# A change to a kernel

A Trainium2 kernel in raw Bass. Each change is traced through the code before it is run; then its result is given, and at the end why.

## The inputs

From the reference program:

~~~python
kernel_name = 'mk_adj_resnorm_d4_adj_64_d46c98'
~~~

The reference program's inputs, by name, type and shape:

~~~text
x: float32 [3327, 64]
adj: float32 [3327, 3327]
L0_gnn_W: float32 [64, 128]
L1_gnn_weight: float32 [64, 64]
L1_gnn_bias: float32 [64]
L2_gnn_W: float32 [128, 64]
L2_gnn_b: float32 [64]
L3_gnn_weight: float32 [64, 64]
L3_gnn_bias: float32 [64]
~~~

## The kernel

This version passes the check below. Parts that the changes do not touch are left out, as marked.

~~~python
import concourse.bass as bass
from concourse import mybir
from contextlib import ExitStack
import numpy as np
P = 128
N = 3327
NT = (N + P - 1) // P
NPAD = NT * P
C = 64
CA = C + 1
CW = 4
W = CW * P
CHUNKS = [(t, min(CW, NT - t)) for t in range(0, NT, CW)]
NC = len(CHUNKS)
NQ = NT // 2
SPLIT = 3
MAX_NEIGH = 100
LN_EPS = 1e-5
MIN_NORM = 1e-15
TANH_CLIP = 1.0 - 1e-05
LN_FLOOR = 1e-18
OFF_ID, OFF_TRI = 0, P
(OFF_W0X, OFF_W0N, OFF_W2X, OFF_W2N, OFF_B1, OFF_B2, OFF_B3, OFF_W1, OFF_W3,
 NPAR) = (2 * P + i * C for i in range(10))
KG = C + 2
DVE_Q = (3, 7, 11)
POOL_Q = tuple(q for q in range(NQ) if q not in DVE_Q)
RING = 8
MK = 5
MR = 2 * MK
WR = 4
def adj_resnorm_program(nc, adjT, xin, xTin, params, out):
    f32, bf16 = mybir.dt.float32, mybir.dt.bfloat16
    u8, i16 = mybir.dt.uint8, mybir.dt.int16
    ALU, ACT, AX = mybir.AluOpType, mybir.ActivationFunctionType, mybir.AxisListType.X
    PAIRS = [(A, J, min(nt, J - I0 + 1), min(nt, J - I0)) for A, (I0, nt) in enumerate(CHUNKS) for J in range(I0, NT)]
    NP_ = len(PAIRS)
    FIRST = [min(k for k, p in enumerate(PAIRS) if p[0] == A) for A in range(NC)]
    LAST = [max(k for k, p in enumerate(PAIRS) if p[0] == A) for A in range(NC)]
    MIRRORS = [sum(1 for p in PAIRS[:k + 1] if p[3]) for k in range(NP_)]
    FLUSH = [(A, max(t, I0 + 1), min(t + CW, NT)) for A, (I0, _) in enumerate(CHUNKS) for t in range(I0, NT, CW)]
    FLUSH_AT = [max(k for k, p in enumerate(PAIRS) if p[0] == A and p[1] < hi) for A, lo, hi in FLUSH]
    FLUSH_OF = {(p[0], p[1]): min(f for f in range(len(FLUSH)) if FLUSH_AT[f] >= k) for k, p in enumerate(PAIRS)}
    SIDE = [(FLUSH_AT[f] + 4, 0, f) for f in range(len(FLUSH))]
    for A in range(NC):
# ... lines 46 to 50 left out
    LOOP = NP_ + 3
    def side_work(s, steps):
        for turn, step, c in SIDE:
            if step in steps and (turn == s or (s == LOOP - 1 and turn > s)):
                steps[step](c)
    LOADS = [("c", c, q) for c in range(NC) for q in range(NQ)]
# ... lines 57 to 64 left out
    HUSE = [("m", 0), ("m", 1)]
# ... lines 66 to 69 left out
    HB = {use: 6 + i % 2 for i, use in enumerate(HUSE)}
    ctx = ExitStack()
    with ctx:
        def sb(name, shape, dt=f32):
            return ctx.enter_context(nc.sbuf_tensor(name, shape, dt))
        def sem(name):
            return ctx.enter_context(nc.semaphore(name))
        def wait(eng, s, v):
            if v > 0:
                eng.wait_ge(s, v)
        par = sb("par", [P, NPAR])
        XA = sb("XA", [P, NT, CA])
        XB = sb("XB", [P, NT, CA])
        w8 = sb("w8", [P, NT, NPAD], u8)
        ring = sb("ring", [P, RING, 2 * W])
        gramM = sb("gramM", [KG, NPAD])
        gramX = sb("gramX", [KG, 2, 2, W])
        mirror = sb("mirror", [P, NPAD])
        scratch = sb("scratch", [P, 15, W])
        pb = sb("pb", [P, 2 * CW * C + 2 * CW * KG + CW * CA])
        tri = sb("tri", [P, P], bf16)
        neg = sb("neg", [P, P], bf16)
        s3 = (mirror[:, 0:NT * SPLIT * C // 2].bitcast(bf16)
              .rearrange("p (t s c) -> p t s c", s=SPLIT, c=C))
        small = sb("small", [P, 16, NT])
        cst = sb("cst", [P, 4])
        one = cst[:, 3:4]
        PS = ctx.enter_context(nc.psum_tensor("PS", [P, 8, W], f32))
        ident = par[:, OFF_ID:OFF_ID + P]
        b_all = lambda off, nt: par[:, off:off + C].unsqueeze(1).to_broadcast([P, nt, C])
        deg, dcl, rdeg0, rdeg2, x2, Bv, coef, Bc, n2, nrm, mean, var, std, rstd, sdot, Av = (
            small[:, i, :] for i in range(16))
# ... lines 102 to 105 left out
        lmb = [scratch[:, i, :] for i in (7, 8)]
        hb = [scratch[:, i, :] for i in (9, 10)]
        kdb = [scratch[:, i, :] for i in (11, 12)]
        ktb = [scratch[:, i, :] for i in (13, 14)]
        maskb = [scratch[:, i, :].bitcast(bf16).rearrange("p (j w) -> p j w", j=2) for i in (0, 1, 2, 11, 12)]
        runb = [scratch[:, (3, 4, 5, 6, 13)[i // 2], (i % 2) * W // 2:(i % 2 + 1) * W // 2].bitcast(bf16) for i in range(MR)]
        sum_pool = scratch[:, 7:9, :].rearrange("p a w -> p (a w)")
        sum_dve = scratch[:, 9:11, :].rearrange("p a w -> p (a w)")
        WB = NT * P // 2
        wide = [scratch[:, :, :].rearrange("p a w -> p (a w)")[:, i * WB:(i + 1) * WB].bitcast(i16)
                .rearrange("p (j w) -> p j w", j=NT) for i in range(WR)]
        widebf = [scratch[:, :, :].rearrange("p a w -> p (a w)")[:, i * WB:(i + 1) * WB].bitcast(bf16)
                  .rearrange("p (j w) -> p j w", j=NT) for i in range(WR)]
        accT = mirror[:, NPAD - W:NPAD]
        yb = pb[:, 0:CW * C].rearrange("p (t c) -> p t c", c=C)
        sq = pb[:, CW * C:2 * CW * C].rearrange("p (t c) -> p t c", c=C)
        rf = pb[:, 2 * CW * C:2 * CW * C + 2 * CW * KG].rearrange("p (t a c) -> p t a c", a=2, c=KG)
        pv = pb[:, 2 * CW * C + 2 * CW * KG:].rearrange("p (t c) -> p t c", c=CA)
        sqall = scratch[:, :, :].rearrange("p a w -> p (a w)")[:, 0:NT * C].rearrange("p (t c) -> p t c", c=C)
        s_par, s_x, s_xTin, s_out = sem("s_par"), sem("s_x"), sem("s_xTin"), sem("s_out")
        s_ld = [sem(f"s_ld{i}") for i in range(RING)]
        s_cst = sem("s_cst")
        s_dve = sem("s_dve")
        s_mask, s_run, s_w8, s_cnt, s_sumd, s_sump, s_sum, s_xT2, s_xT2c = (
            sem("s_" + n) for n in ("mask", "run", "w8", "cnt", "sumd", "sump", "sum", "xT2", "xT2c"))
        S_ = {st: {n: sem(f"{n}{st}") for n in ("grp", "accT", "z", "var", "std", "new", "xT", "xTc",
                                                 "sup")} for st in (0, 2)}
        s_d2, s_D, s_relu, s_v, s_r, s_a, s_l, s_L, s_h, s_hT, s_kd, s_kt, s_agg = (
            sem("q_" + n) for n in ("d2", "D", "relu", "v", "r", "a", "l", "L", "h", "hT", "kd", "kt", "agg"))
        s_mT, s_mc, s_rf, s_t, s_lv, s_go1, s_fl = (sem("q_" + n) for n in ("mT", "mc", "rf", "t", "lv", "go1", "fl"))
        s_pacc, s_prow, s_pagg, s_pT, s_pTc, s_pz, s_pzr, s_n2, s_nrm, s_th, s_v1, s_sd1, s_x1 = (
            sem("p_" + n) for n in ("acc", "row", "agg", "T", "Tc", "z", "zr", "n2", "nrm", "th", "var", "std", "x1"))
        s_wdv, s_wac, s_l3, s_y3, s_v3, s_sd3, s_o3 = (sem("t_" + n) for n in ("wdv", "wac", "l3", "y", "var", "std", "o"))
        block = ctx.enter_context(nc.Block())
        def bc(ap, nt, c=C):
            return ap.unsqueeze(2).to_broadcast([P, nt, c])
        slot = lambda n: ring[:, n % RING, :]
        WACT = [I for I in range(NT) if I % 3 == 2]
        WDVE = [I for I in range(NT) if I % 3 != 2]
        G3 = CHUNKS
        def summed(g):
            c, q = divmod(g, NQ)
            if q in POOL_Q:
                return s_sump, c * (len(POOL_Q) - 1) + max(POOL_Q.index(q), 1)
            return s_sumd, c * len(DVE_Q) + DVE_Q.index(q) + 1
        @block.sync
        def _(sp):
            sp.dma_start(XA[:, :, 0:C], xin).then_inc(s_x, 16)
            sp.dma_start(par[:, :], params).then_inc(s_par, 16)
            for n, (kind, k, q) in enumerate(LOADS):
                if n == RING:
                    sp.dma_start(gramM[0:C, :], xTin).then_inc(s_xTin, 16)
                m = n - RING
                if m >= 0:
                    mk, mi, mq = LOADS[m]
                    if mk == "p":
                        wait(sp, s_kd, mi + 1)
                        wait(sp, s_kt, MIRRORS[mi])
                    elif m < L1_BASE:
                        wait(sp, s_mask, m + 1)
                        wait(sp, S_[0]["grp"], m + 1)
                        wait(sp, *summed(m))
                    else:
                        wait(sp, S_[2]["grp"], m - L2_BASE + 1)
                if kind == "c":
                    I0, nt = CHUNKS[k]
                    J0 = NT - 2 - 2 * q
                    dst = slot(n).rearrange("p (j w) -> p j w", j=2)[:, :, 0:nt * P]
                    src = adjT[J0 * P:(J0 + 2) * P, I0 * P:(I0 + nt) * P].rearrange("(j p) w -> p j w", p=P)
                    sp.dma_start(dst, src).then_inc(s_ld[n % RING], 16)
                else:
                    A, J, nb, nm = PAIRS[k]
                    I0 = CHUNKS[A][0]
                    sp.dma_start(slot(n)[:, 0:nb * P],
                                 adjT[J * P:(J + 1) * P, I0 * P:(I0 + nb) * P]).then_inc(s_ld[n % RING], 16)
                    if nm:
                        dst = slot(n)[:, W:W + nm * P].rearrange("p (b f) -> p b f", f=P)
                        src = adjT[I0 * P:(I0 + nm) * P, J * P:(J + 1) * P].rearrange("(b p) f -> p b f", p=P)
                        sp.dma_start(dst, src).then_inc(s_ld[n % RING], 16)
            for g, (I0, nt) in enumerate(G3):
                wait(sp, s_o3, g + 1)
                sp.dma_start(out[:, I0:I0 + nt, :], XA[:, I0:I0 + nt, 0:C]).then_inc(s_out, 16)
            wait(sp, s_out, 16 * len(G3))
        def arrived(eng, n):
            wait(eng, s_ld[n % RING], ARRIVE[n])
        def tiles():
            for c in range(NC):
                for u in range(NT):
                    yield c * NT + u, c, u, NT - 1 - u
        @block.gpsimd
        def _(pool):
            nc.gpsimd.memset(neg[:, :], -1.0)
            nc.gpsimd.memset(cst[:, 0:1], LN_EPS)
            nc.gpsimd.memset(cst[:, 1:2], LN_FLOOR)
            nc.gpsimd.memset(cst[:, 2:3], -float(2 * P - MAX_NEIGH))
            nc.gpsimd.memset(one, 1.0).then_inc(s_cst, 1)
            for c in range(NC):
                w = CHUNKS[c][1] * P
                both = sum_pool[:, 0:2 * w]
                load = lambda q: slot(c * NQ + q).rearrange("p (j w) -> p j w", j=2)[:, :, 0:w]
                sums = both.rearrange("p (j w) -> p j w", j=2)
                arrived(pool, c * NQ)
                wait(pool, s_sum, c)
                for q in POOL_Q[1:]:
                    arrived(pool, c * NQ + q)
                    nc.gpsimd.tensor_tensor(sums, load(0) if q == 1 else sums, load(q), ALU.add).then_inc(s_sump, 1)
                    wait(pool, *summed(c * NQ + q))
            for s in range(NP_ + 3):
                k = s - 1
                if 0 <= k < NP_:
                    w = PAIRS[k][2] * P
                    wait(pool, s_l, k + 1)
                    nc.gpsimd.tensor_tensor(lpb[k % 2][:, 0:w], lpb[k % 2][:, 0:w], lmb[k % 2][:, 0:w],
                                       ALU.subtract).then_inc(s_L, 1)
                k = s - 2
                if 0 <= k < NP_:
                    w = PAIRS[k][2] * P
                    wait(pool, s_h, k + 1)
                    arrived(pool, L1_BASE + k)
                    wait(pool, s_agg, k - 1)
                    nc.gpsimd.tensor_tensor(kdb[k % 2][:, 0:w], hb[k % 2][:, 0:w], slot(L1_BASE + k)[:, 0:w],
                                       ALU.mult).then_inc(s_kd, 1)
        @block.vector
        def _(dve):
            chain = [0]
            def link(ins):
                chain[0] += 1
                ins.then_inc(s_dve, 1)
                dve.wait_ge(s_dve, chain[0])
            v = nc.vector
            def norm_first(y, s, lo, hi, done):
                nt = hi - lo
                link(v.reduce_sum(mean[:, lo:hi], y, AX))
                link(v.tensor_scalar(mean[:, lo:hi], mean[:, lo:hi], 1.0 / C, None, ALU.mult))
                link(v.tensor_tensor(y, y, bc(mean[:, lo:hi], nt), ALU.subtract))
                link(v.tensor_tensor(s, y, y, ALU.mult))
                v.reduce_sum(var[:, lo:hi], s, AX).then_inc(done, 1)
            def norm_last(y, dst, lo, hi):
                link(v.reciprocal(rstd[:, lo:hi], std[:, lo:hi]))
                return v.tensor_tensor(dst, y, bc(rstd[:, lo:hi], hi - lo), ALU.mult)
            def column_sums(c):
                w = 2 * CHUNKS[c][1] * P
                wait(dve, s_sump, (c + 1) * (len(POOL_Q) - 1))
                v.tensor_tensor(sum_dve[:, 0:w], sum_dve[:, 0:w], sum_pool[:, 0:w], ALU.add).then_inc(s_sum, 1)
            def post_b(st, c):
                I0, nt = CHUNKS[c]
                hi = I0 + nt
                q = S_[st]
                X = XA[:, I0:hi, 0:C]
                y, s = yb[:, 0:nt, :], sq[:, 0:nt, :]
                z = PS[:, 6, 0:nt * 2 * C].rearrange("p (t a c) -> p t a c", a=2, c=C)
                wait(dve, q["z"], c + 1)
                if st == 0:
                    link(v.tensor_copy(deg[:, I0:hi], PS[:, 5, 0:nt]))
                    link(v.tensor_scalar(rdeg0[:, I0:hi], deg[:, I0:hi], 1.0, None, ALU.add))
                    link(v.tensor_scalar(rdeg2[:, I0:hi], rdeg0[:, I0:hi], 1.0, None, ALU.max))
                    link(v.reciprocal(rdeg0[:, I0:hi], rdeg0[:, I0:hi]))
                    link(v.reciprocal(rdeg2[:, I0:hi], rdeg2[:, I0:hi]))
                    link(v.tensor_tensor(y, z[:, :, 0, :], bc(rdeg0[:, I0:hi], nt), ALU.mult))
                    link(v.tensor_tensor(y, z[:, :, 1, :], y, ALU.add))
                    link(v.tensor_tensor(y, y, X, ALU.add))
                else:
                    link(v.tensor_tensor(y, z[:, :, 0, :], bc(rdeg2[:, I0:hi], nt), ALU.mult))
                    link(v.tensor_tensor(y, z[:, :, 1, :], y, ALU.add))
                    link(v.tensor_tensor(y, y, b_all(OFF_B2, nt), ALU.add))
                    link(v.tensor_scalar(y, y, 0.0, None, ALU.max))
                    link(v.tensor_tensor(s, y, y, ALU.mult))
                    v.reduce_sum(n2[:, I0:hi], s, AX).then_inc(s_n2, 1)
                    wait(dve, s_nrm, 1 + c + 1)
                    link(v.tensor_scalar(nrm[:, I0:hi], nrm[:, I0:hi], 1e-12, None, ALU.max))
                    link(v.reciprocal(nrm[:, I0:hi], nrm[:, I0:hi]))
                    link(v.tensor_tensor(y, y, bc(nrm[:, I0:hi], nt), ALU.mult))
                    link(v.tensor_tensor(y, y, X, ALU.add))
                norm_first(y, s, I0, hi, q["var"])
            def post_c(st, c):
                I0, nt = CHUNKS[c]
                hi = I0 + nt
                q = S_[st]
                y, s = yb[:, 0:nt, :], sq[:, 0:nt, :]
                new = XB[:, I0:hi, 0:C]
                wait(dve, q["std"], c + 1)
                if st == 2:
                    norm_last(y, new, I0, hi).then_inc(q["new"], 1)
                    return
                link(norm_last(y, new, I0, hi))
                link(v.tensor_tensor(s, new, new, ALU.mult))
                link(v.reduce_sum(x2[:, I0:hi], s, AX))
                x2c = x2[:, I0:hi].unsqueeze(2)
                v.tensor_scalar(XB[:, I0:hi, C:CA], x2c, 1.0, None, ALU.add)
                wait(dve, q["xT"], c)
                v.tensor_scalar(rf[:, 0:nt, 0, 0:C], new, -2.0, None, ALU.mult)
                v.tensor_copy(rf[:, 0:nt, 0, C:C + 1], x2c)
                v.memset(rf[:, 0:nt, 0, C + 1:KG], 1.0).then_inc(q["new"], 1)
            def support(c):
                I0, nt = CHUNKS[c]
                wait(dve, S_[2]["sup"], c + 1)
                z = PS[:, 4, 0:nt * C].rearrange("p (t c) -> p t c", c=C)
                y, s = yb[:, 0:nt, :], sq[:, 0:nt, :]
                sc = float(2 ** (127 - MAX_NEIGH))
                link(v.tensor_scalar(y, z, sc, None, ALU.mult))
                link(v.tensor_copy(s3[:, I0:I0 + nt, 0, :], y))
                link(v.tensor_tensor(s, y, s3[:, I0:I0 + nt, 0, :], ALU.subtract))
                link(v.tensor_copy(s3[:, I0:I0 + nt, 1, :], s))
                v.tensor_tensor(s3[:, I0:I0 + nt, 2, :], s, s3[:, I0:I0 + nt, 1, :],
                                ALU.subtract).then_inc(s_x1, 1)
            v.memset(mirror[C:2 * C, 0:P], 0.0)
            wait(dve, s_par, 16)
            v.tensor_copy(tri[:, :], par[:, OFF_TRI:OFF_TRI + P]).then_inc(s_cst, 1)
            def hooks(st, c, q):
                if c < 0:
                    return
                if q == 0 and st == 0:
                    column_sums(c)
                if q == 6:
                    post_b(st, c)
                if q == 7:
                    post_c(st, c)
                if q == 10 and st == 2:
                    support(c)
            def mask(g):
                c, q = divmod(g, NQ)
                w = CHUNKS[c][1] * P
                arrived(dve, g)
                wait(dve, s_cnt, 2 * (g - MK) + 2)
                v.tensor_scalar(maskb[g % MK][:, :, 0:w],
                                slot(g).rearrange("p (j w) -> p j w", j=2)[:, :, 0:w],
                                0.0, None, ALU.not_equal).then_inc(s_mask, 1)
            NG = NC * NQ
            mask(0)
            for g in range(NG):
                c, q = divmod(g, NQ)
                w = CHUNKS[c][1] * P
                if g + 1 < NG:
                    mask(g + 1)
                wait(dve, s_mask, g + 1)
                t = 2 * g
                m = maskb[g % MK]
                wait(dve, s_cnt, t + 3 - MR)
                if q > 0:
                    link(v.tensor_tensor(runb[(t + 1) % MR][:, 0:w], runb[t % MR][:, 0:w], m[:, 1, 0:w], ALU.add))
                    last = v.tensor_tensor(runb[(t + 2) % MR][:, 0:w], runb[(t + 1) % MR][:, 0:w], m[:, 0, 0:w], ALU.add)
                else:
                    last = v.tensor_tensor(runb[(t + 2) % MR][:, 0:w], m[:, 1, 0:w], m[:, 0, 0:w], ALU.add)
                last.then_inc(s_run, 1)
                wait(dve, s_run, g + 1)
                if q in DVE_Q:
                    sums = sum_dve[:, 0:2 * w].rearrange("p (j w) -> p j w", j=2)
                    load = slot(g).rearrange("p (j w) -> p j w", j=2)[:, :, 0:w]
                    if q == DVE_Q[0]:
                        wait(dve, S_[0]["z"], c)
                        v.tensor_copy(sums, load).then_inc(s_sumd, 1)
                    else:
                        v.tensor_tensor(sums, sums, load, ALU.add).then_inc(s_sumd, 1)
                    wait(dve, *summed(g))
                hooks(0, c - 1, q)
            for q in range(NQ):
                hooks(0, NC - 1, q)
            link(v.tensor_scalar(dcl[:, :], deg[:, :], 1e-8, None, ALU.max))
            link(v.reciprocal(dcl[:, :], dcl[:, :]))
            link(v.tensor_scalar(Bv[:, :], x2[:, :], -1.0, 1.0, ALU.mult, ALU.add))
            link(v.tensor_scalar(coef[:, :], Bv[:, :], MIN_NORM, 0.5, ALU.max, ALU.mult))
            link(v.tensor_tensor(coef[:, :], coef[:, :], dcl[:, :], ALU.mult))
            v.tensor_tensor(Bc[:, :], Bv[:, :], coef[:, :], ALU.mult).then_inc(s_go1, 1)
            def gram_rows(A):
                I0, nt = CHUNKS[A]
                x2c = x2[:, I0:I0 + nt].unsqueeze(2)
                wait(dve, S_[0]["xT"], NC)
                wait(dve, s_mT, 2 * A)
                for a in (0, 1):
                    v.tensor_copy(rf[:, 0:nt, a, 0:C], XB[:, I0:I0 + nt, 0:C])
                    v.tensor_copy(rf[:, 0:nt, a, C + a:C + a + 1], x2c)
                    last = v.memset(rf[:, 0:nt, a, C + 1 - a:C + 2 - a], 1.0)
                last.then_inc(s_rf, 1)
            def flush(f):
                A, lo, hi = FLUSH[f]
                if lo >= hi:
                    return
                wait(dve, s_agg, FLUSH_AT[f] + 1)
                wait(dve, s_fl, f)
                src = PS[C:2 * C, 2 + f % 2, (lo % CW) * P:(lo % CW + hi - lo) * P]
                dst = mirror[C:2 * C, lo * P:hi * P]
                if A == 0:
                    v.tensor_copy(dst, src).then_inc(s_fl, 1)
                else:
                    v.tensor_tensor(dst, src, dst, ALU.add).then_inc(s_fl, 1)
            def aggregate(A):
                lo, nt = CHUNKS[A]
                hi = lo + nt
                X = XB[:, lo:hi, 0:C]
                rows = PS[:, A % 2, 0:nt * P].rearrange("p (t a c) -> p t a c", a=2, c=C)
                V, U = pv[:, 0:nt, 0:C], pv[:, 0:nt, C:CA]
# ... lines 397 to 407 left out
                link(v.tensor_tensor(p2, V, bc(Bc[:, lo:hi], nt), ALU.mult))
                v.tensor_tensor(p2, p2, p1, ALU.subtract).then_inc(s_pagg, 1)
            def tangent(A):
                lo, nt = CHUNKS[A]
                hi = lo + nt
                z = PS[:, A % 2, 0:nt * C].rearrange("p (t c) -> p t c", c=C)
                wait(dve, s_pz, A + 1)
                link(v.tensor_tensor(XA[:, lo:hi, 0:C], z, b_all(OFF_B1, nt), ALU.add))
                link(v.tensor_tensor(yb[:, 0:nt, :], XA[:, lo:hi, 0:C], XA[:, lo:hi, 0:C], ALU.mult))
                link(v.reduce_sum(n2[:, lo:hi], yb[:, 0:nt, :], AX))
                v.memset(sdot[:, lo:hi], 0.0).then_inc(s_pzr, 1)
            steps = {0: flush, 3: aggregate, 7: tangent, 8: gram_rows}
            gram_rows(0)
            for s in range(LOOP):
                k = s - 1
                if 0 <= k < NP_:
# ... lines 424 to 426 left out
                    wait(dve, s_t, k + 1)
                    v.tensor_scalar(tb[k % 2][:, 0:w], tb[k % 2][:, 0:w], TANH_CLIP, None, ALU.min).then_inc(s_a, 1)
                k = s
                if k < NP_:
                    w = PAIRS[k][2] * P
                    wait(dve, s_D, k + 1)
                    wait(dve, s_relu, k + 1)
                    v.scalar_tensor_tensor(rb[k % 3][:, 0:w], PS[:, 4, 0:w], MIN_NORM, d2b[k % 2][:, 0:w],
                                           ALU.max, ALU.mult).then_inc(s_v, 1)
                k = s - 2
                if 0 <= k < NP_:
                    w = PAIRS[k][2] * P
                    wait(dve, s_L, k + 1)
                    wait(dve, s_kd, k - 1)
                    wait(dve, s_hT, MIRRORS[k - 2] if k >= 2 else 0)
                    v.tensor_tensor(hb[k % 2][:, 0:w], lpb[k % 2][:, 0:w], rb[k % 3][:, 0:w], ALU.mult).then_inc(s_h, 1)
                k = s - 3
                if 0 <= k < NP_ and PAIRS[k][3]:
# ... lines 445 to 448 left out
                    v.tensor_tensor(ktb[k % 2][:, 0:wm], PS[:, HB[("h", k)], 0:wm],
                                    slot(L1_BASE + k)[:, W:W + wm], ALU.mult).then_inc(s_kt, 1)
                side_work(s, steps)
            Y = XA[:, :, 0:C]
            wait(dve, s_nrm, 1)
            v.tensor_scalar(nrm[:, :], nrm[:, :], MIN_NORM, None, ALU.max).then_inc(s_v1, 1)
            wait(dve, s_v1, 1)
            link(v.reciprocal(Av[:, :], nrm[:, :]))
# ... lines 457 to 461 left out
            wait(dve, s_sd1, 1)
            norm_last(Y, Y, 0, NT).then_inc(s_x1, 1)
            done_w = [0]
            def widen(I):
                wait(dve, s_l3, I - WR + 1)
                v.tensor_scalar(wide[I % WR], w8[:, :, I * P:(I + 1) * P], float(P), None,
                                ALU.mult).then_inc(s_wdv, 1)
            for I in WDVE:
                if I < WR:
# ... lines 471 to 475 left out
            for g, (I0, nt) in enumerate(G3):
# ... lines 477 to 483 left out
                    part = PS[:, (i // 2) % 4, 0:2 * SPLIT * C].rearrange("p (t s c) -> p t c s", s=SPLIT, c=C)
                    last = v.tensor_reduce(y[:, i - I0:i - I0 + 2, :], part, AX, ALU.add)
                last.then_inc(s_y3, 1)
                wait(dve, s_y3, g + 1)
                link(v.tensor_tensor(y, y, XB[:, I0:hi, 0:C], ALU.add))
                link(v.tensor_tensor(y, y, b_all(OFF_B3, nt), ALU.add))
                norm_first(y, s, I0, hi, s_v3)
                wait(dve, s_sd3, g + 1)
                norm_last(y, XA[:, I0:hi, 0:C], I0, hi).then_inc(s_o3, 1)
        @block.scalar
        def _(act):
            a = nc.scalar
            def copy_accT(st, c):
                nt = CHUNKS[c][1]
                wait(act, S_[st]["grp"], (c + 1) * NQ)
                wait(act, S_[st]["z"], c)
                a.copy(accT[:, 0:nt * P], PS[:, c % 2, 0:nt * P]).then_inc(S_[st]["accT"], 1)
            def deviation(lo, hi, ready, n, done):
                wait(act, ready, n)
                a.activation(std[:, lo:hi], var[:, lo:hi], ACT.Sqrt, bias=cst[:, 0:1], scale=1.0 / C).then_inc(done, 1)
            def norm_std(st, c):
                I0, nt = CHUNKS[c]
                if st == 2:
                    wait(act, s_n2, c + 1)
                    a.activation(nrm[:, I0:I0 + nt], n2[:, I0:I0 + nt], ACT.Sqrt).then_inc(s_nrm, 1)
                deviation(I0, I0 + nt, S_[st]["var"], c + 1, S_[st]["std"])
            def copy_xT(st, c):
                I0, nt = CHUNKS[c]
                wait(act, S_[st]["xT"], c + 1)
                rows = KG if st == 0 else C
                a.copy(gramM[0:rows, I0 * P:(I0 + nt) * P], PS[0:rows, 7, 0:nt * P]).then_inc(S_[st]["xTc"], 1)
            def hooks(st, c, u):
                if c < 0:
                    return
                if u == 3:
                    copy_accT(st, c)
                if u == 14:
                    norm_std(st, c)
                if u == 20:
                    copy_xT(st, c)
            wait(act, s_cst, 2)
            for t, c, u, J in tiles():
                I0, nt = CHUNKS[c]
                wait(act, s_cnt, t + 1)
                a.activation(w8[:, J, I0 * P:(I0 + nt) * P], PS[:, 2 + t % 3, 0:nt * P], ACT.Relu,
                             bias=cst[:, 2:3]).then_inc(s_w8, 1)
                hooks(0, c - 1, u)
            for u in range(NT):
                hooks(0, NC - 1, u)
            def moving_copy(A):
                nt = CHUNKS[A][1]
                for a_ in (0, 1):
                    use = 2 * A + a_
                    wait(act, s_mT, use + 1)
                    wait(act, s_D, FIRST[A - 1] if A >= 2 else 0)
                    a.copy(gramX[:, A % 2, a_, 0:nt * P], PS[0:KG, HB[("m", use)], 0:nt * P]).then_inc(s_mc, 1)
            def acc_copy(A):
                lo, nt = CHUNKS[A]
                wait(act, s_agg, LAST[A] + 1)
                a.copy(mirror[0:C, lo * P:(lo + nt) * P], PS[0:C, A % 2, 0:nt * P]).then_inc(s_pacc, 1)
            def agg_copy(A):
                lo, nt = CHUNKS[A]
                wait(act, s_pT, A + 1)
                a.copy(mirror[0:C, lo * P:(lo + nt) * P], PS[0:C, A % 2, 0:nt * P]).then_inc(s_pTc, 1)
            steps = {1: acc_copy, 5: agg_copy, 10: moving_copy}
            a.preload_act_table_set("natural_log_exp_and_others")
            moving_copy(0)
            for s in range(LOOP):
                k = s
                if k < NP_:
                    w = PAIRS[k][2] * P
                    wait(act, s_d2, k + 1)
                    wait(act, s_l, k - 1)
                    a.activation(d2b[k % 2][:, 0:w], PS[:, 5, 0:w], ACT.Relu).then_inc(s_relu, 1)
                k = s - 1
                if 0 <= k < NP_:
                    w = PAIRS[k][2] * P
                    wait(act, s_a, k + 1)
                    wait(act, s_h, k - 1)
                    a.activation(lpb[k % 2][:, 0:w], tb[k % 2][:, 0:w], ACT.Ln, bias=1.0)
                    a.activation(lmb[k % 2][:, 0:w], tb[k % 2][:, 0:w], ACT.Ln, bias=1.0, scale=-1.0).then_inc(s_l, 1)
                k = s
                if k < NP_:
                    w = PAIRS[k][2] * P
                    wait(act, s_v, k + 1)
                    a.activation(rb[k % 3][:, 0:w], rb[k % 3][:, 0:w], ACT.Ln, bias=cst[:, 1:2]).then_inc(s_lv, 1)
                    wait(act, s_lv, k + 1)
                    a.activation(rb[k % 3][:, 0:w], rb[k % 3][:, 0:w], ACT.Exp, scale=-0.5).then_inc(s_r, 1)
                side_work(s, steps)
            wait(act, s_pzr, NC)
            a.activation(nrm[:, :], n2[:, :], ACT.Sqrt).then_inc(s_nrm, 1)
            wait(act, s_v1, 1)
            a.activation(sdot[:, :], nrm[:, :], ACT.Tanh).then_inc(s_th, 1)
            deviation(0, NT, s_v1, 2, s_sd1)
            def widen(I):
                wait(act, s_l3, I - WR + 1)
                a.activation(wide[I % WR], w8[:, :, I * P:(I + 1) * P], ACT.Copy, scale=float(P)).then_inc(s_wac, 1)
            wait(act, s_x1, 1)
            for I in WACT:
                if I < WR:
                    widen(I)
            for c in range(NC):
                I0, nt = CHUNKS[c]
                wait(act, s_xT2, c + 1)
                a.copy(gramM[0:C, I0 * P:(I0 + nt) * P], PS[0:C, 7, 0:nt * P]).then_inc(s_xT2c, 1)
            for c in range(NC):
                for u in range(NT):
                    hooks(2, c, u)
            todo = [I for I in WACT if I >= WR]
            for g, (I0, nt) in enumerate(G3):
                while todo and todo[0] < I0 + nt + WR:
                    widen(todo.pop(0))
                deviation(I0, I0 + nt, s_v3, g + 1, s_sd3)
        @block.tensor
        def _(pe):
            T = nc.tensor
            def project(st, c):
                I0, nt = CHUNKS[c]
                WX, WN = (OFF_W0X, OFF_W0N) if st == 0 else (OFF_W2X, OFF_W2N)
                wait(pe, s_xTin, 16)
                wait(pe, S_[st]["accT"], c + 1)
                wait(pe, S_[st]["var"], c)
                for i in range(nt):
                    o = i * 2 * C
# ... lines 608 to 614 left out
                if st == 0:
                    wait(pe, s_sum, c + 1)
                    w = nt * P
                    for i in range(nt):
                        T.matmul(PS[:, 5, i:i + 1], sum_dve[:, i * P:(i + 1) * P], one, start=True, stop=False)
                        last = T.matmul(PS[:, 5, i:i + 1], sum_dve[:, w + i * P:w + (i + 1) * P], one,
                                        start=False, stop=True)
                last.then_inc(S_[st]["z"], 1)
            def x_transposes(st, c):
                I0, nt = CHUNKS[c]
                wait(pe, S_[st]["new"], c + 1)
                wait(pe, S_[st]["xTc"], c)
                for i in range(nt):
                    src = rf[:, i, 0, :] if st == 0 else XB[:, I0 + i, 0:C]
                    rows = KG if st == 0 else C
                    last = T.transpose(PS[0:rows, 7, i * P:(i + 1) * P], src, ident)
                last.then_inc(S_[st]["xT"], 1)
            def supports(c):
                I0, nt = CHUNKS[c]
                wait(pe, S_[2]["xTc"], c + 1)
                wait(pe, s_x1, 1 + c)
                for i in range(nt):
                    t = I0 + i
                    last = T.matmul(PS[:, 4, i * C:(i + 1) * C], gramM[0:C, t * P:(t + 1) * P],
                                    par[0:C, OFF_W3:OFF_W3 + C], start=True, stop=True)
                last.then_inc(S_[2]["sup"], 1)
            def hooks(st, c, q):
                if c < 0:
                    return
                if q == 2:
                    project(st, c)
                if q == 9:
                    x_transposes(st, c)
                if q == 11 and st == 2:
                    supports(c)
            def stream(st, base):
                sems = S_[st]
                for g in range(NC * NQ):
# ... lines 653 to 656 left out
                    if q == 0:
                        wait(pe, sems["accT"], c - 1)
                    for half, jj in ((0, 1), (1, 0)):
                        last = T.matmul(PS[half * C:(half + 1) * C, c % 2, 0:w], XA[:, J0 + jj, 0:C],
                                        slot(base + g)[:, jj * W:jj * W + w], start=(q == 0), stop=(q == NQ - 1),
                                        skip_group_check=True)
                    last.then_inc(sems["grp"], 1)
                    for u in (2 * q, 2 * q + 1) if st == 0 else ():
                        t, jj = c * NT + u, 1 - u % 2
                        bank = PS[:, 2 + t % 3, 0:w]
                        wait(pe, s_mask, g + 1)
                        wait(pe, s_w8, t - 2)
                        last = T.matmul(bank, tri[:, :], maskb[g % MK][:, jj, 0:w], start=True, stop=(u == 0))
                        if u == 1:
                            last = T.matmul(bank, neg[:, :], maskb[g % MK][:, 1, 0:w], start=False, stop=True)
                        elif u > 1:
                            wait(pe, s_run, g if u % 2 == 0 else g + 1)
                            last = T.matmul(bank, neg[:, :], runb[t % MR][:, 0:w], start=False, stop=True)
                        last.then_inc(s_cnt, 1)
                    if st == 2 and g % 2 == 1 and g // 2 < NC:
                        own_transposes(g // 2)
# ... lines 678 to 680 left out
            def own_transposes(c):
                I0, nt = CHUNKS[c]
                wait(pe, s_xT2c, c)
                for i in range(nt):
                    last = T.transpose(PS[0:C, 7, i * P:(i + 1) * P], XA[:, I0 + i, 0:C], ident)
                last.then_inc(s_xT2, 1)
            wait(pe, s_par, 16)
            wait(pe, s_x, 16)
            wait(pe, s_cst, 2)
            stream(0, 0)
            def moving_transposes(A):
                nt = CHUNKS[A][1]
                wait(pe, s_rf, A + 1)
                for a_ in (0, 1):
                    release(("m", 2 * A + a_))
                    for i in range(nt):
                        last = T.transpose(PS[0:KG, HB[("m", 2 * A + a_)], i * P:(i + 1) * P], rf[:, i, a_, :], ident)
                    last.then_inc(s_mT, 1)
            def release(use):
                n = HUSE.index(use)
                if n >= 2:
                    kind, i = HUSE[n - 2]
                    if kind == "m":
                        wait(pe, s_mc, i + 1)
                    else:
                        wait(pe, s_kt, MIRRORS[i])
            def gram(k):
                A, J, nb, _ = PAIRS[k]
                w = nb * P
                G = gramM[:, J * P:(J + 1) * P]
                wait(pe, s_mc, 2 * A + 2)
                wait(pe, s_relu, k)
                T.matmul(PS[:, 5, 0:w], G, gramX[:, A % 2, 1, 0:w], start=True, stop=True).then_inc(s_d2, 1)
                wait(pe, s_v, k)
                T.matmul(PS[:, 4, 0:w], G, gramX[:, A % 2, 0, 0:w], start=True, stop=True).then_inc(s_D, 1)
            def sum_rows(A):
                lo, nt = CHUNKS[A]
                wait(pe, s_pacc, A + 1)
                wait(pe, s_fl, max(f for f in range(len(FLUSH)) if FLUSH[f][0] <= A and FLUSH[f][1] < lo + nt) + 1)
                for i in range(nt):
                    last = T.transpose(PS[:, A % 2, i * P:(i + 1) * P], mirror[:, (lo + i) * P:(lo + i + 1) * P], ident)
                last.then_inc(s_prow, 1)
            def agg_transposes(A):
                wait(pe, s_pagg, A + 1)
                for i in range(CHUNKS[A][1]):
                    last = T.transpose(PS[0:C, A % 2, i * P:(i + 1) * P], sq[:, i, :], ident)
                last.then_inc(s_pT, 1)
            def agg_project(A):
                lo, nt = CHUNKS[A]
                wait(pe, s_pTc, A + 1)
                for i in range(nt):
                    last = T.matmul(PS[:, A % 2, i * C:(i + 1) * C], mirror[0:C, (lo + i) * P:(lo + i + 1) * P],
                                    par[0:C, OFF_W1:OFF_W1 + C], start=True, stop=True)
                last.then_inc(s_pz, 1)
            steps = {2: sum_rows, 4: agg_transposes, 6: agg_project, 9: moving_transposes}
            wait(pe, S_[0]["xTc"], NC)
            wait(pe, s_w8, NC * NT)
            wait(pe, s_go1, 1)
            moving_transposes(0)
# ... lines 740 to 772 left out
            stream(2, L2_BASE)
            wait(pe, s_x1, 1 + NC)
            for I in range(NT):
                if I in WACT:
# ... lines 777 to 788 left out
_INPUTS = ("adjT", "xin", "xT", "params")
def kernel(x, adj, L0_gnn_W, L1_gnn_weight, L1_gnn_bias, L2_gnn_W, L2_gnn_b, L3_gnn_weight, L3_gnn_bias):
# ... lines 791 to 803 left out
    xT = np.ascontiguousarray(np.pad(np.asarray(x), ((0, pad), (0, 0))).T)
    arrays = {"adjT": adjT, "xin": xin, "xT": xT, "params": params}
    nc = bacc.Bacc("TRN2", target_bir_lowering=False, num_devices=1)
    args = [nc.dram_tensor(n, arrays[n].shape, mybir.dt.float32, kind="ExternalInput").ap() for n in _INPUTS]
    out = nc.dram_tensor("out", (P, NT, C), mybir.dt.float32, kind="ExternalOutput").ap()
# ... lines 809 to 813 left out
~~~

## The check

Each version is built for the chip and then run in the instruction-level simulator with its race detector on. The run must end, and the outputs must be finite and agree with the reference within bounds. A version can fail by a data race, a semaphore race, a deadlock, NaN or inf, wrong values, a read of memory that it has not written, or a refusal by the build. The simulator fills memory that was never written with NaN and refuses most reads of bytes that still belong to an earlier tile.

## Change 1, to the kernel above

~~~diff
--- before.py
+++ after.py
@@ -83,7 +83,7 @@
         w8 = sb("w8", [P, NT, NPAD], u8)
         ring = sb("ring", [P, RING, 2 * W])
         gramM = sb("gramM", [KG, NPAD])
-        gramX = sb("gramX", [KG, 2, 2, W])
+        gramX = sb("gramX", [P, 2, 2, W])
         mirror = sb("mirror", [P, NPAD])
         scratch = sb("scratch", [P, 15, W])
         pb = sb("pb", [P, 2 * CW * C + 2 * CW * KG + CW * CA])
@@ -109,7 +109,7 @@
         ktb = [scratch[:, i, :] for i in (13, 14)]
         maskb = [scratch[:, i, :].bitcast(bf16).rearrange("p (j w) -> p j w", j=2) for i in (0, 1, 2, 11, 12)]
         runb = [scratch[:, (3, 4, 5, 6, 13)[i // 2], (i % 2) * W // 2:(i % 2 + 1) * W // 2].bitcast(bf16) for i in range(MR)]
-        sum_pool = scratch[:, 7:9, :].rearrange("p a w -> p (a w)")
+        sum_pool = [gramX[:, i, :, :].rearrange("p a w -> p (a w)") for i in (0, 1)]
         sum_dve = scratch[:, 9:11, :].rearrange("p a w -> p (a w)")
         WB = NT * P // 2
         wide = [scratch[:, :, :].rearrange("p a w -> p (a w)")[:, i * WB:(i + 1) * WB].bitcast(i16)
@@ -125,10 +125,10 @@
         s_par, s_x, s_xTin, s_out = sem("s_par"), sem("s_x"), sem("s_xTin"), sem("s_out")
         s_ld = [sem(f"s_ld{i}") for i in range(RING)]
         s_cst = sem("s_cst")
-        s_dve = sem("s_dve")
-        s_mask, s_run, s_w8, s_cnt, s_sumd, s_sump, s_sum, s_xT2, s_xT2c = (
-            sem("s_" + n) for n in ("mask", "run", "w8", "cnt", "sumd", "sump", "sum", "xT2", "xT2c"))
-        S_ = {st: {n: sem(f"{n}{st}") for n in ("grp", "accT", "z", "var", "std", "new", "xT", "xTc",
+        s_dve, s_act = sem("s_dve"), sem("s_act")
+        s_mask, s_run, s_odd, s_w8, s_cnt, s_sumd, s_sump, s_sum, s_xT2, s_xT2c = (
+            sem("s_" + n) for n in ("mask", "run", "odd", "w8", "cnt", "sumd", "sump", "sum", "xT2", "xT2c"))
+        S_ = {st: {n: sem(f"{n}{st}") for n in ("grp", "accT", "z", "var", "std", "feat", "new", "xT", "xTc",
                                                  "sup")} for st in (0, 2)}
         s_d2, s_D, s_relu, s_v, s_r, s_a, s_l, s_L, s_h, s_hT, s_kd, s_kt, s_agg = (
             sem("q_" + n) for n in ("d2", "D", "relu", "v", "r", "a", "l", "L", "h", "hT", "kd", "kt", "agg"))
@@ -201,11 +201,11 @@
             nc.gpsimd.memset(one, 1.0).then_inc(s_cst, 1)
             for c in range(NC):
                 w = CHUNKS[c][1] * P
-                both = sum_pool[:, 0:2 * w]
+                both = sum_pool[c % 2][:, 0:2 * w]
                 load = lambda q: slot(c * NQ + q).rearrange("p (j w) -> p j w", j=2)[:, :, 0:w]
                 sums = both.rearrange("p (j w) -> p j w", j=2)
                 arrived(pool, c * NQ)
-                wait(pool, s_sum, c)
+                wait(pool, s_sum, c - 1)
                 for q in POOL_Q[1:]:
                     arrived(pool, c * NQ + q)
                     nc.gpsimd.tensor_tensor(sums, load(0) if q == 1 else sums, load(q), ALU.add).then_inc(s_sump, 1)
@@ -233,11 +233,12 @@
                 ins.then_inc(s_dve, 1)
                 dve.wait_ge(s_dve, chain[0])
             v = nc.vector
-            def norm_first(y, s, lo, hi, done):
-                nt = hi - lo
+            def centre(y, lo, hi):
                 link(v.reduce_sum(mean[:, lo:hi], y, AX))
                 link(v.tensor_scalar(mean[:, lo:hi], mean[:, lo:hi], 1.0 / C, None, ALU.mult))
-                link(v.tensor_tensor(y, y, bc(mean[:, lo:hi], nt), ALU.subtract))
+                return v.tensor_tensor(y, y, bc(mean[:, lo:hi], hi - lo), ALU.subtract)
+            def norm_first(y, s, lo, hi, done):
+                link(centre(y, lo, hi))
                 link(v.tensor_tensor(s, y, y, ALU.mult))
                 v.reduce_sum(var[:, lo:hi], s, AX).then_inc(done, 1)
             def norm_last(y, dst, lo, hi):
@@ -245,8 +246,9 @@
                 return v.tensor_tensor(dst, y, bc(rstd[:, lo:hi], hi - lo), ALU.mult)
             def column_sums(c):
                 w = 2 * CHUNKS[c][1] * P
+                wait(dve, s_sumd, (c + 1) * len(DVE_Q))
                 wait(dve, s_sump, (c + 1) * (len(POOL_Q) - 1))
-                v.tensor_tensor(sum_dve[:, 0:w], sum_dve[:, 0:w], sum_pool[:, 0:w], ALU.add).then_inc(s_sum, 1)
+                v.tensor_tensor(sum_dve[:, 0:w], sum_dve[:, 0:w], sum_pool[c % 2][:, 0:w], ALU.add).then_inc(s_sum, 1)
             def post_b(st, c):
                 I0, nt = CHUNKS[c]
                 hi = I0 + nt
@@ -276,7 +278,7 @@
                     link(v.reciprocal(nrm[:, I0:hi], nrm[:, I0:hi]))
                     link(v.tensor_tensor(y, y, bc(nrm[:, I0:hi], nt), ALU.mult))
                     link(v.tensor_tensor(y, y, X, ALU.add))
-                norm_first(y, s, I0, hi, q["var"])
+                centre(y, I0, hi).then_inc(q["var"], 1)
             def post_c(st, c):
                 I0, nt = CHUNKS[c]
                 hi = I0 + nt
@@ -284,18 +286,7 @@
                 y, s = yb[:, 0:nt, :], sq[:, 0:nt, :]
                 new = XB[:, I0:hi, 0:C]
                 wait(dve, q["std"], c + 1)
-                if st == 2:
-                    norm_last(y, new, I0, hi).then_inc(q["new"], 1)
-                    return
-                link(norm_last(y, new, I0, hi))
-                link(v.tensor_tensor(s, new, new, ALU.mult))
-                link(v.reduce_sum(x2[:, I0:hi], s, AX))
-                x2c = x2[:, I0:hi].unsqueeze(2)
-                v.tensor_scalar(XB[:, I0:hi, C:CA], x2c, 1.0, None, ALU.add)
-                wait(dve, q["xT"], c)
-                v.tensor_scalar(rf[:, 0:nt, 0, 0:C], new, -2.0, None, ALU.mult)
-                v.tensor_copy(rf[:, 0:nt, 0, C:C + 1], x2c)
-                v.memset(rf[:, 0:nt, 0, C + 1:KG], 1.0).then_inc(q["new"], 1)
+                norm_last(y, new, I0, hi).then_inc(q["feat"], 1)
             def support(c):
                 I0, nt = CHUNKS[c]
                 wait(dve, S_[2]["sup"], c + 1)
@@ -308,6 +299,7 @@
                 link(v.tensor_copy(s3[:, I0:I0 + nt, 1, :], s))
                 v.tensor_tensor(s3[:, I0:I0 + nt, 2, :], s, s3[:, I0:I0 + nt, 1, :],
                                 ALU.subtract).then_inc(s_x1, 1)
+            v.memset(rf[:, :, 0, C + 1:KG], 1.0)
             v.memset(mirror[C:2 * C, 0:P], 0.0)
             wait(dve, s_par, 16)
             v.tensor_copy(tri[:, :], par[:, OFF_TRI:OFF_TRI + P]).then_inc(s_cst, 1)
@@ -323,6 +315,8 @@
                 if q == 10 and st == 2:
                     support(c)
             def mask(g):
+                if g >= NC * NQ:
+                    return
                 c, q = divmod(g, NQ)
                 w = CHUNKS[c][1] * P
                 arrived(dve, g)
@@ -335,19 +329,20 @@
             for g in range(NG):
                 c, q = divmod(g, NQ)
                 w = CHUNKS[c][1] * P
-                if g + 1 < NG:
-                    mask(g + 1)
                 wait(dve, s_mask, g + 1)
                 t = 2 * g
                 m = maskb[g % MK]
                 wait(dve, s_cnt, t + 3 - MR)
                 if q > 0:
-                    link(v.tensor_tensor(runb[(t + 1) % MR][:, 0:w], runb[t % MR][:, 0:w], m[:, 1, 0:w], ALU.add))
+                    wait(dve, s_run, g)
+                    v.tensor_tensor(runb[(t + 1) % MR][:, 0:w], runb[t % MR][:, 0:w], m[:, 1, 0:w], ALU.add).then_inc(s_odd, 1)
+                mask(g + 1)
+                if q > 0:
+                    wait(dve, s_odd, g - c)
                     last = v.tensor_tensor(runb[(t + 2) % MR][:, 0:w], runb[(t + 1) % MR][:, 0:w], m[:, 0, 0:w], ALU.add)
                 else:
                     last = v.tensor_tensor(runb[(t + 2) % MR][:, 0:w], m[:, 1, 0:w], m[:, 0, 0:w], ALU.add)
                 last.then_inc(s_run, 1)
-                wait(dve, s_run, g + 1)
                 if q in DVE_Q:
                     sums = sum_dve[:, 0:2 * w].rearrange("p (j w) -> p j w", j=2)
                     load = slot(g).rearrange("p (j w) -> p j w", j=2)[:, :, 0:w]
@@ -355,11 +350,12 @@
                         wait(dve, S_[0]["z"], c)
                         v.tensor_copy(sums, load).then_inc(s_sumd, 1)
                     else:
+                        wait(dve, s_sumd, summed(g)[1] - 1)
                         v.tensor_tensor(sums, sums, load, ALU.add).then_inc(s_sumd, 1)
-                    wait(dve, *summed(g))
                 hooks(0, c - 1, q)
             for q in range(NQ):
                 hooks(0, NC - 1, q)
+            wait(dve, S_[0]["new"], NC)
             link(v.tensor_scalar(dcl[:, :], deg[:, :], 1e-8, None, ALU.max))
             link(v.reciprocal(dcl[:, :], dcl[:, :]))
             link(v.tensor_scalar(Bv[:, :], x2[:, :], -1.0, 1.0, ALU.mult, ALU.add))
@@ -487,7 +483,7 @@
                 wait(dve, s_y3, g + 1)
                 link(v.tensor_tensor(y, y, XB[:, I0:hi, 0:C], ALU.add))
                 link(v.tensor_tensor(y, y, b_all(OFF_B3, nt), ALU.add))
-                norm_first(y, s, I0, hi, s_v3)
+                centre(y, I0, hi).then_inc(s_v3, 1)
                 wait(dve, s_sd3, g + 1)
                 norm_last(y, XA[:, I0:hi, 0:C], I0, hi).then_inc(s_o3, 1)
         @block.scalar
@@ -501,12 +497,32 @@
             def deviation(lo, hi, ready, n, done):
                 wait(act, ready, n)
                 a.activation(std[:, lo:hi], var[:, lo:hi], ACT.Sqrt, bias=cst[:, 0:1], scale=1.0 / C).then_inc(done, 1)
+            act_chain = [0]
+            def link(ins):
+                act_chain[0] += 1
+                ins.then_inc(s_act, 1)
+                act.wait_ge(s_act, act_chain[0])
+            def squares(y, dst, lo, hi):
+                for i in range(hi - lo):
+                    last = a.activation(sq[:, i, :], y[:, i, :], ACT.Square, accum_out=dst[:, lo + i:lo + i + 1])
+                link(last)
             def norm_std(st, c):
                 I0, nt = CHUNKS[c]
                 if st == 2:
                     wait(act, s_n2, c + 1)
                     a.activation(nrm[:, I0:I0 + nt], n2[:, I0:I0 + nt], ACT.Sqrt).then_inc(s_nrm, 1)
+                wait(act, S_[st]["var"], c + 1)
+                squares(yb, var, I0, I0 + nt)
                 deviation(I0, I0 + nt, S_[st]["var"], c + 1, S_[st]["std"])
+            def features(c):
+                I0, nt = CHUNKS[c]
+                hi = I0 + nt
+                wait(act, S_[0]["feat"], c + 1)
+                squares(XB[:, I0:hi, 0:C], x2, I0, hi)
+                wait(act, S_[0]["xT"], c)
+                a.activation(XB[:, I0:hi, C:CA], x2[:, I0:hi].unsqueeze(2), ACT.Identity, bias=1.0)
+                a.copy(rf[:, 0:nt, 0, C:C + 1], x2[:, I0:hi].unsqueeze(2))
+                a.mul(rf[:, 0:nt, 0, 0:C], XB[:, I0:hi, 0:C], -2.0).then_inc(S_[0]["new"], 1)
             def copy_xT(st, c):
                 I0, nt = CHUNKS[c]
                 wait(act, S_[st]["xT"], c + 1)
@@ -519,7 +535,9 @@
                     copy_accT(st, c)
                 if u == 14:
                     norm_std(st, c)
-                if u == 20:
+                if u == 17 and st == 0:
+                    features(c)
+                if u == 22:
                     copy_xT(st, c)
             wait(act, s_cst, 2)
             for t, c, u, J in tiles():
@@ -536,7 +554,7 @@
                     use = 2 * A + a_
                     wait(act, s_mT, use + 1)
                     wait(act, s_D, FIRST[A - 1] if A >= 2 else 0)
-                    a.copy(gramX[:, A % 2, a_, 0:nt * P], PS[0:KG, HB[("m", use)], 0:nt * P]).then_inc(s_mc, 1)
+                    a.copy(gramX[0:KG, A % 2, a_, 0:nt * P], PS[0:KG, HB[("m", use)], 0:nt * P]).then_inc(s_mc, 1)
             def acc_copy(A):
                 lo, nt = CHUNKS[A]
                 wait(act, s_agg, LAST[A] + 1)
@@ -593,6 +611,8 @@
             for g, (I0, nt) in enumerate(G3):
                 while todo and todo[0] < I0 + nt + WR:
                     widen(todo.pop(0))
+                wait(act, s_v3, g + 1)
+                squares(yb, var, I0, I0 + nt)
                 deviation(I0, I0 + nt, s_v3, g + 1, s_sd3)
         @block.tensor
         def _(pe):
@@ -622,7 +642,7 @@
                 last.then_inc(S_[st]["z"], 1)
             def x_transposes(st, c):
                 I0, nt = CHUNKS[c]
-                wait(pe, S_[st]["new"], c + 1)
+                wait(pe, S_[st]["new" if st == 0 else "feat"], c + 1)
                 wait(pe, S_[st]["xTc"], c)
                 for i in range(nt):
                     src = rf[:, i, 0, :] if st == 0 else XB[:, I0 + i, 0:C]
@@ -710,9 +730,9 @@
                 G = gramM[:, J * P:(J + 1) * P]
                 wait(pe, s_mc, 2 * A + 2)
                 wait(pe, s_relu, k)
-                T.matmul(PS[:, 5, 0:w], G, gramX[:, A % 2, 1, 0:w], start=True, stop=True).then_inc(s_d2, 1)
+                T.matmul(PS[:, 5, 0:w], G, gramX[0:KG, A % 2, 1, 0:w], start=True, stop=True).then_inc(s_d2, 1)
                 wait(pe, s_v, k)
-                T.matmul(PS[:, 4, 0:w], G, gramX[:, A % 2, 0, 0:w], start=True, stop=True).then_inc(s_D, 1)
+                T.matmul(PS[:, 4, 0:w], G, gramX[0:KG, A % 2, 0, 0:w], start=True, stop=True).then_inc(s_D, 1)
             def sum_rows(A):
                 lo, nt = CHUNKS[A]
                 wait(pe, s_pacc, A + 1)
~~~

### Trace

1. Hunks in order.
- `gramX` goes from `[KG, 2, 2, W]` to `[P, 2, 2, W]`.
- `sum_pool` moves from scratch rows 7–8 to two buffers, `gramX[:, i]`.
- New semaphores: `s_act`, `s_odd`, and `feat` for stages 0 and 2.
- Pool uses `sum_pool[c % 2]` and waits `s_sum, c - 1`.
- `centre` is split from `norm_first`. `column_sums` gains an `s_sumd` wait. `post_b` ends with `centre`, and `post_c` with `feat`.
- One early `memset` covers column C+1 of `rf`.
- The mask/run loop is reordered: `s_odd` is added, and the waits after `last` and after the sums are removed.
- DVE waits `new` before the `dcl` work. The final loop uses `centre`.
- ACT gains `link`, `squares` and `features`; `copy_xT` moves from u=20 to u=22.
- `gramX` uses are sliced `0:KG`. `x_transposes` waits `feat` in stage 2.

2. Sizes. NT=26, NQ=13, NC=7 and the last chunk has nt=2. `gramX` holds 2·2·512·4 = 8192 bytes per partition before and after, since a tensor with fewer rows still reserves its bytes on all partitions. Each buffer flattens to 1024 columns, and 2w is at most 1024. The semaphores listed total 85, against the 256 on the core that the Trainium skill's overview gives, of which some are reserved.

3. Does Pool overwrite a buffer still being read? Chunk c writes buffer c%2, last read by `column_sums(c-2)`, which brings `s_sum` to c-1. That is exactly `wait(pool, s_sum, c - 1)`: c=2 waits 1, c=6 waits 5. Pool's own accumulation is still chained by `wait(pool, *summed(...))`.

4. Does `gramX` meet its later use? `moving_copy(0)` writes buffer 0, last read by `column_sums(6)`. That read increments `s_sum` to 7, `project` waits for it and raises `z`, and DVE's `post_b` waits for that. DVE then reaches `s_go1`, which PE awaits before `moving_transposes(0)`, and ACT awaits `s_mT`. The order is a semaphore chain. Chunk 5's buffer 1 is earlier still.

5. `sum_dve` without the waits after each add. At q=3 the copy waits `z` ≥ c, so `project(c-1)` has read the buffer and `column_sums(c-1)` has finished. At q=7 `summed(g)[1] - 1` is 3c+1, at q=11 it is 3c+2. `column_sums(c)` waits 3(c+1), the full count, before any later chunk adds to it. The removed waits have replacements at each consumer.

6. The run chain.
- g=0: wait `s_mask` 1, `mask(1)`, then `last` writes runb[2] and `s_run` becomes 1.
- g=1: wait `s_run` 1, the odd sum writes runb[3], `s_odd` becomes 1; `mask(2)`; `wait(dve, s_odd, g - c)` is 1; `last` writes runb[4].
- g=13 (c=1, q=0): no odd sum. g=14: the wait is 13, being 12 odd sums of chunk 0 plus one.
- g=90: 90-6 = 84 = 7·12.

PE's odd tile waits `s_run` g+1, and `last` was issued only after `s_odd` was seen, so the odd buffer is written. The even tile needs `s_run` g, its own producer.

7. Could `mask(g+1)` overwrite a `maskb` slot that is still read? The slot was used by group g-4. `s_cnt` ≥ 2g-6 covers PE's reads. DVE's own reads end with `s_run` g-3, and DVE has observed at least `s_run` g-1 by then (at q=0 the preceding q=12 group waited for it). The runb reuse wait `t + 3 - MR` is unchanged and covers tile t-8. `mask(91)` returns at once through `g >= NC * NQ`.

8. Normalisation in stages 0 and 2. `centre` links the mean, then the subtraction raises `var`. ACT waits it, then squares `yb` into `sq` with `accum_out=var[...]`, links the last, and takes the square root. ScalarE is strict FIFO per the TensorE page of the Trainium skill, and the last instruction's increment is awaited before `var` is read. `accum_out` needs a per-row sum; the activation-table page gives the accumulator as summing the results along the free dimension. Whether it begins afresh at each instruction is not stated there; the one-column destinations fit ordinary row sums. All operands are fp32 SBUF, and Square is listed among the cheap functions.

9. Sharing of `yb` and `sq`. `post_c` waits `std`, raised after the linked squares, before DVE reads or rewrites `yb`. In stage 2, DVE's reduction of `sq` raises `s_n2`, which ACT waits before writing `sq`. `support(c)` writes `sq` after `post_c`'s `std` wait. In stage 0 only ACT writes `sq`; DVE's next use comes after `wait(dve, S_[0]["new"], NC)`.

10. `features`. It waits `feat` c+1, so `XB` is complete, then squares into `x2` and links. `rf` is rewritten only after `xT` ≥ c, when PE has read the previous chunk. Three ACT writes follow, with `new` on the last, in FIFO order. Who writes column C+1? The start-up `memset`, ahead of the `tri` copy that raises `s_cst`, which PE awaits to 2. No stage 0 write touches that column; `gram_rows` comes after `xT` = 7. `bias=1.0` is a form that the Ln calls already use.

11. Deadlock, middle chunk. ACT at u=14 needs `var`, given by DVE in iteration q=6; tile u=14 needs only mask 7 and the run of group 6, both issued before that hook. DVE at q=7 waits `std`, already reachable, having issued mask 8 and run 7. Tile u=17 needs the run of group 8, issued after `post_c`; then `features` has `feat`. PE at q=9 waits `new`; tile 19 needs `s_w8` only through tile 16, so ACT is not held. `copy_xT` at u=22 follows PE's q=9. The drain runs the same order: 3, 14, 17, 22. No cycle shows.

12. Stage 2 and the final loop. PE waits `feat` there, raised by `post_c`, and nothing waits stage 2's `new`. In the final loop ACT squares `yb`; the definition of `y` is among left-out lines, while its index `i - I0` agrees with a chunk buffer. DVE waits `s_sd3` before reusing it. The middle norm keeps `norm_first`, and its `s_v1` wait of 2 stays.

13. Weighing. No ordering gap or wrong count was found. The riskiest new access is ACT's write of `rf` and `x2` where DVE used to write; `wait(act, S_[0]["xT"], c)` and DVE's wait on `new` close it. Residual doubt rests on accumulator behaviour and the unprinted `y`. The forecast is a pass.

Verdict before the run: it passes the check (chance of passing: 83 in 100).

### Result

The version passed the check.

## Why change 1 passed

A near version failed with a data race:

~~~text
RaceCondition: Single-core race (core 0)
READ(small) without proper synchronization with prior op WRITE(small) which is Activation instruction #271, but this READ is only synchronized with Activation instructions through #270.
Prior Instruction I-5624 : ACT Activation wait:S[feat0]>=7 out=[dt.float32@pb_set+256:[[1300, 128], [1, 64]], dt.float32@small_set+128:[[416, 128], [1, 1]]] in=[dt.float32@XB_set+1560:[[1690, 128], [1, 64]], 0, 1, 0] func=ActivationFunctionType.Square  update:S[s_act]++1
[cut]
~~~

From that version to this one:

~~~diff
--- before.py
+++ after.py
@@ -356,4 +356,5 @@
             for q in range(NQ):
                 hooks(0, NC - 1, q)
+            wait(dve, S_[0]["new"], NC)
             link(v.tensor_scalar(dcl[:, :], deg[:, :], 1e-8, None, ALU.max))
             link(v.reciprocal(dcl[:, :], dcl[:, :]))
@@ -504,5 +505,6 @@
             def squares(y, dst, lo, hi):
                 for i in range(hi - lo):
-                    link(a.activation(sq[:, i, :], y[:, i, :], ACT.Square, accum_out=dst[:, lo + i:lo + i + 1]))
+                    last = a.activation(sq[:, i, :], y[:, i, :], ACT.Square, accum_out=dst[:, lo + i:lo + i + 1])
+                link(last)
             def norm_std(st, c):
                 I0, nt = CHUNKS[c]
~~~

The change moves the last writer of `x2` from DVE to ACT. Before it, the reduction into `x2` was linked on DVE, the engine that later reads all 26 columns in `link(v.tensor_scalar(Bv[:, :], x2[:, :], -1.0, 1.0, ALU.mult, ALU.add))`. Now ACT writes them in `features`, through `squares(XB[:, I0:hi, 0:C], x2, I0, hi)`.

For chunks 0 to 5 later `std` waits cover those writes. For chunk 6 DVE's last look at ACT is the `std` wait in `post_c`, which precedes `features(6)`. `wait(dve, S_[0]["new"], NC)` closes the gap: `new` is raised by the last ACT instruction in `features`, after the linked squares.

The near version lacked that line. Its message shows I-5624, a Square waiting on `feat0` ≥ 7, writing `small` at element 128 = 4·26 + 24, so column 24 of `x2`, the first tile of chunk 6. The reader was synchronized only through #270, likely that `std` activation. The reader is not named; the `Bv` line is likely, being the first DVE read of `x2` after the loop.

The near version linked every square, a stricter form, so the looser linking is not its cause. The rule, an order between engines needs an awaited semaphore, comes from the message and the Trainium skill.

The trace in hindsight. The forecast was right. Step 10 put the `x2` write on ACT with `new` raised last, step 9 cited the DVE wait on `new`, and step 13 named that wait as what closes it. Its account did not single out chunk 6, where alone the wait is needed.

One remark in step 8 is unsupported: the ScalarE page names relu, copy, identity and abs as the cheap functions, and gives Square only in its list of functions and its 1-ULP row. No ordering rested on it. The recount agrees: 85 semaphores; `g - c` = 84 = 7·12 at g=90; `s_cnt` ≥ 2g-6 for the mask slot; 3c+1 and 3c+2 for the sums.

Step 8 rested on a guess that `accum_out` starts afresh in each instruction; the pass settles that for the simulator, and a chip was not run. Step 12 leaned on the left-out definition of `y`, also settled there by the pass. Steps 4 and 11 use parts of `project` and `stream` that are not fully printed.

To carry over. When a computation moves to another engine, find each read of its result that used to follow it on the old engine, and check the last chunk: earlier waits may cover every chunk but that one.
